# A change to a kernel

A Trainium2 kernel in raw Bass. Each change is traced through the code before it is run; then its result is given, and at the end why.

## The inputs

From the reference program:

~~~python
kernel_name = 'mk_xattn_ffn_d2_seqx_r8_ec6e37'
~~~

The reference program's inputs, by name, type and shape:

~~~text
x: float32 [4, 512, 128]
ctx_1024: float32 [4, 154, 128]
mask_BxS2_if0: int32 [4, 154]
L0_xattn_Wk: float32 [128, 128]
L0_xattn_bk: float32 [128]
L0_xattn_Wv: float32 [128, 128]
L0_xattn_bv: float32 [128]
L0_xattn_Wq: float32 [128, 128]
L0_xattn_bq: float32 [128]
L0_xattn_Woff: float32 [80, 128]
L0_xattn_boff: float32 [80]
L0_xattn_Wo: float32 [128, 128]
L0_xattn_bo: float32 [128]
L0_ffn_gate_w: float32 [32, 128]
L0_ffn_w1: float32 [32, 128, 96]
L0_ffn_w3: float32 [32, 128, 96]
L0_ffn_w2: float32 [32, 96, 128]
L0_ffn_e_bias: float32 [32]
L1_xattn_Wq: float32 [16, 128, 8]
L1_xattn_bq: float32 [16, 8]
L1_xattn_Wk: float32 [16, 128, 8]
L1_xattn_bk: float32 [16, 8]
L1_xattn_Wv: float32 [16, 128, 8]
L1_xattn_bv: float32 [16, 8]
L1_xattn_gamma: float32 [128]
L1_xattn_beta: float32 [128]
L1_ffn_gate_W: float32 [8, 128]
L1_ffn_W_gate: float32 [8, 512, 128]
L1_ffn_W_up: float32 [8, 512, 128]
L1_ffn_W_down: float32 [8, 128, 512]
~~~

## The kernel

This version passes the check below. Parts that the changes do not touch are left out, as marked.

~~~python
import math
from collections import namedtuple
from contextlib import ExitStack
import concourse.bass as bass
from concourse import mybir
F32 = mybir.dt.float32
F32R = mybir.dt.float32r
BF16 = mybir.dt.bfloat16
I32 = mybir.dt.int32
U32 = mybir.dt.uint32
ALU = mybir.AluOpType
ACT = mybir.ActivationFunctionType
AX_X = mybir.AxisListType.X
P = 128
B, S, D = 4, 512, 128
M = 154
H, HD = 16, 8
NK = 5
QT = S // P
GH = 4
NG = H // GH
HK = H * NK
CW = 162
E0, I0, K0 = 32, 96, 4
E1, F1D = 8, 512
C1 = E1 * F1D // P
SINK = 20
EPS = 1e-5
EXP_FLOOR = -87.33654
NT = B * QT
TOKENS = B * S
STEPS = NG * NK
ALL_STEPS = B * STEPS
PREP_SLOTS = 17
OH_LEAD = 2
SCATTER_FIRST = 24
POST_SLOTS = {11: [9], 12: [10], 13: [11], 14: [13], 15: [14], 16: [15], 17: [16], 18: [17, 19], 19: [20], 20: [22], 21: [23],
              22: [21]}
SCATTER_SLOT = 22
for _n in range(16):
    POST_SLOTS.setdefault(SCATTER_SLOT + _n, []).append(SCATTER_FIRST + _n)
HALVES = (slice(0, 2), slice(2, 4))
TURN_BANKS, Y_BANKS, LG_BANKS, RANK_BANKS = (0, 1), (2, 4), (3, 6), (2, 1)
POST_LAST = max(POST_SLOTS)
FILLS_AT_ONCE, SP_FILLS, BANDS_FIRST = 4, 16, 2
SLOTS_OH = 5
PT_BANK = (7, 1)
SHIFT_USES = (("xn0", 0), ("xn0", 1), ("xn0", 2), ("xn1", 0), ("xn0", 3), ("xn1", 1), ("xn1", 2))
PREP_USES = ("xnT", "qT", "off", "qhg", "tab1", "tab0", "dxT")
FIRST_TURNS = ("tab1", "xnT", "qT", "off", "tab0", "qhg", "dxT")
FIRST_BANKS = {"tab1": 0, "xnT": 3, "qT": 4, "off": 7, "tab0": 2, "qhg": 1, "dxT": 4}
FIRST_PE = ("tab1", 3, 4, 6, "tab0", 8, 15)
FIRST_ACT = (1, 2, 3, 4, 6)
FIRST_DVE = (0, 2, 5, "tab1", 7, "turns", "wrap", "place", "floor", "tab0", 15, 9, 16)
DVE_PREPS = {7: (7, "turns"), 8: ("wrap", "place"), 9: ("floor", 9)}
FIRST_POOL = (0, "tab1", "tab0", 3)
POST_USES = ("ctxT", "y", "xnT", "lg", "rank")
T0 = K0 * TOKENS // P + E0
REGION = TOKENS + P
XS_ROWS = E0 * REGION + T0 * P
PAIRS = T0 // 2
XPAIRS, YPAIRS = 6, 3
TAIL_PAIR = 8
KV_BANKS = (7, 5)
VALUE_BANKS = (6, 4)
XB0, YB0 = 12, 6
SHIFTED = (0, 1, 7, 13, 19)
SCALED = [it for it in range(1, SINK - 1) if it + 1 not in SHIFTED]
K1 = 2
CHUNKS = F1D // P
TILES = K1 * TOKENS // P + E1 - 1
PAD_ROW = K1 * TOKENS
SCALED_RESULTS = tuple((b, (1,)) for b in range(B))
LANES_MADE = 4
GATHERED = [16 * K0 * B] * QT + [0] * 2
SCATTERED = [16 * K0 * NT // 2] * 2 + [0]
XBUFS, YBUFS = 6, 3
PERIOD = 3 * NG
FRONT_FIRST, BACK_LAST = -11, 25
MAX_FIRST = -4
GATHER_FIRST, ADD_FIRST = -26, -16
Q_SLOTS = {-7: 0, -5: 1, -4: 2, -2: 3}
MAX_UNITS = []
for _g in range(NG):
    MAX_UNITS += [("max", _g, 0), ("max", _g, 1)]
    if _g >= 1:
        MAX_UNITS.append(("turn", _g - 1, 0))
    MAX_UNITS += [("max", _g, 2), ("max", _g, 3)]
MAX_UNITS.append(("turn", NG - 1, 0))
MAX_BANKS = (2, 6)
N_MAX = len(MAX_UNITS)
def slots_of(r_of_batch):
    return [(b, r_of_batch - PERIOD * b) for b in range(B)]
SIDE = {}
for _r in range(FRONT_FIRST, PERIOD * (B - 1) + BACK_LAST + 1):
    for _b in range(B):
        _q = _r - PERIOD * _b
        if _q in (3, 6, 9, 12):
            SIDE["ott", _b, _q // 3 - 1] = len(SIDE)
    for _b in range(B):
        _q = _r - PERIOD * _b
        if _q == -8:
            SIDE["xn2T", _b, 0] = len(SIDE)
        if _q in Q_SLOTS:
            SIDE["q", _b, Q_SLOTS[_q]] = len(SIDE)
        if _q == 23:
            SIDE["xn3T", _b, 0] = len(SIDE)
        if _q == 25:
            SIDE["cost", _b, 0] = len(SIDE)
SPLIT_SLOTS = [25 + n for n in range(10)] + [38 + n for n in range(5)]
EXPERT_LOADS = 8
LOAD_STEPS = [8 + 4 * n for n in range(EXPERT_LOADS)]
N_CONSTS, N_LATE = 16, 19
INDEX_STEP = 17
TABLE_IN_RANGE = "the tile table is made on the chip: row sums of tile counts bounded by the shapes, and an expert held to the last one"
Norm = namedtuple("Norm", "st mv log rstd shift")
_OUTS = [((B, S, D), "float32")]
class Steps:
    def __init__(self, eng, sem):
        self.eng, self.sem, self.n = eng, sem, 0
# ... lines 121 to 126 left out
    def link(self, ins):
        self.tick(ins)
        self.settle()
def seq_kernel(nc, a, out):
    ctx = ExitStack()
    with ctx:
        def sb(name, shape, dt=F32, where=ctx):
            return where.enter_context(nc.sbuf_tensor(name, shape, dt))
        def sem(name):
            return ctx.enter_context(nc.semaphore(name))
        PS = ctx.enter_context(nc.psum_tensor("PS", [P, 8, 512], F32))
        index = nc.dram_tensor("index", [2, HK, S], BF16).ap()
        xs = nc.dram_tensor("xs", [XS_ROWS, D], F32).ap()
        ys = nc.dram_tensor("ys", [T0 * P, D], F32).ap()
        xrows = nc.dram_tensor("xrows", [TOKENS, D], F32).ap()
        zrows = nc.dram_tensor("zrows", [PAD_ROW + TILES * P, D], F32).ap()
# ... lines 143 to 178 left out
        XR = sb("XR", [P, NT, D])
        CST = sb("CST", [P, NT, E1])
# ... lines 181 to 192 left out
        NA, NB, NC = norm("a"), norm("b"), norm("c")
# ... lines 194 to 353 left out
        INV_SQRT = 1.0 / math.sqrt(HD)
        def prep_use(b, use):
            return len(PREP_USES) * b + PREP_USES.index(use)
        def prep_turn(b, use):
            return prep_use(b, use) if b else FIRST_TURNS.index(use)
        def prep_bank(b, use):
            return PS[:, 4 if b else FIRST_BANKS[use], :]
        def table_slots(b, first, second):
            return ((first if b else "tab1", "tab1", 1), (second if b else "tab0", "tab0", 0))
        def post_use(b, use):
            return len(POST_USES) * b + POST_USES.index(use)
        def steps():
            for g in range(ALL_STEPS + STEPS + POST_LAST + 1 - STEPS):
                yield g
        def parts(g):
# ... lines 369 to 373 left out
        def _(sp):
# ... lines 375 to 412 left out
            store_index(0)
            for g in range(ALL_STEPS):
                b, n = divmod(g, STEPS)
                if n == INDEX_STEP and b + 1 < B:
# ... lines 417 to 428 left out
            sp.wait_ge(s["tables_made"], 1)
            for e in range(0, SP_FILLS, FILLS_AT_ONCE):
                _, rows = nc.values_load_multi_w_load_instructions(efilli[0:1, e:e + FILLS_AT_ONCE], [mybir.EngineType.SP], min_val=0, max_val=XS_ROWS - P,
                                                                   skip_runtime_bounds_check_because=TABLE_IN_RANGE)
                for row in rows:
# ... lines 434 to 471 left out
        def _(pool):
# ... lines 473 to 478 left out
            def prep(b, n):
                if n == 0:
                    for i in range(2):
                        if b:
                            pool.wait_ge(s["prep_ps"], prep_use(b - 1, "tab1") + 1)
                        src = cx[:, b, P + i:P + i + 32].unsqueeze(2).to_broadcast([D, 32, GH])
                        pool.tensor_copy(ctail[:, i, :].rearrange("p (r j) -> p r j", j=GH), src).then_inc(s["tails"], 1)
                if n == 3:
                    if b == 0:
                        pool.wait_ge(s["late_in"], 16 * N_LATE)
                        pool.tensor_copy(irowb[:], irow[:]).then_inc(s["consts_made"], 1)
                        pool.tensor_copy(upperb[:], upper[:]).then_inc(s["consts_made"], 1)
                        pool.memset(onesb[:], 1.0).then_inc(s["consts_made"], 1)
                        for i in range(2):
                            pool.tensor_scalar(bmask[:, i], bqk1[:, i], pcol[:, 3 + i:4 + i], None, ALU.mult).then_inc(s["consts_made"], 1)
                    pool.wait_ge(s["xn0_ready"], b + 1)
                    rows = XR[:, b * QT:(b + 1) * QT]
                    pool.tensor_tensor(rows, rows, bo[:].unsqueeze(1).to_broadcast([P, QT, D]), ALU.add).then_inc(s["bias_added"], 1)
                for i, (at, _, ch) in enumerate(table_slots(b, 11, 13)):
                    if n == at:
                        tt = T1[:, b % 2]
                        tabf, tabr = (xnT[:], qT[:]) if b else first_tabs
                        pool.wait_ge(s["tab_f"], 4 * b + 2 * i + 2)
                        c.link(pool.tensor_copy(tt[:, 0, ch], tabf))
                        pool.tensor_tensor(tabr, tabf, tt[:, 0, ch], ALU.subtract).then_inc(s["tab_split"], 1)
                        pool.wait_ge(s["tab_split"], 2 * b + i + 1)
                        c.link(pool.tensor_copy(tt[:, 1, ch], tabr))
                        pool.tensor_tensor(tt[:, 2, ch], tabr, tt[:, 1, ch], ALU.subtract).then_inc(s["tab_ready"], 1)
                        pool.wait_ge(s["tab_ready"], 2 * b + i + 1)
            def raw_scores(q):
                d = dxg[:, (q // NG) % 2, q % NG]
                if q:
                    pool.wait_ge(s["sc_in"], q)
                pool.wait_ge(s["pkr_ready"], q + 1)
                c.link(pool.tensor_tensor(sc[:], pkr[:, :, 1, :], d, ALU.mult))
                pool.tensor_tensor(sc[:], sc[:], pkr[:, :, 0, :], ALU.add).then_inc(s["sc_raw"], 1)
            def lower_scores(q):
                pool.wait_ge(s["peak_ready"], q + 1)
                pool.tensor_tensor(sc[:], sc[:], sm[:, 0, :].unsqueeze(1).to_broadcast([P, NK, QT * GH]), ALU.subtract)\
                    .then_inc(s["sc_in"], 1)
            def weights(q):
                d = dxg[:, (q // NG) % 2, q % NG]
                w = coef[:, q % 2].rearrange("p q k s -> p k s q")
                pool.wait_ge(s["share_ready"], q + 1)
                if q >= 2:
                    pool.wait_ge(s["vw_ready"], 2 * (q - 1))
                c.link(pool.tensor_tensor(w[:, :, 0, :], ee[:], sm[:, 2, :].unsqueeze(1).to_broadcast([P, NK, QT * GH]), ALU.mult))
                pool.tensor_tensor(w[:, :, 1, :], w[:, :, 0, :], d, ALU.mult).then_inc(s["coef_ready"], 1)
            def weigh_values(q, half, g):
                pool.wait_ge(s["coef_ready"], q + 1)
                pool.wait_ge(s["vv_used"], NK * (q + 1))
                pool.wait_ge(s["oh_main"], min(g + OH_LEAD + 1, ALL_STEPS))
                mine = slice(half * QT * GH // 2, (half + 1) * QT * GH // 2)
                w = coef[:, q % 2, mine].rearrange("p q k s -> p q (k s)").unsqueeze(2).to_broadcast([P, QT * GH // 2, HD, NK * 2])
                v = vv[:, q % 3, mine].rearrange("p q c k s -> p q c (k s)")
                pool.tensor_tensor(v, v, w, ALU.mult).then_inc(s["vw_ready"], 1)
            def scatter_rows(b, n):
                t, k = divmod(n, K0)
                pool.wait_ge(s["rows_made"], b + 1 if b < B - 1 else B + t // 2)
                pool.indirect_dma_start(xs[:], bass.IndirectOffsetOnAxis(ap=row0[:, QT * b + t, k:k + 1], axis=0),
                                        xn1[:, b % 2, t, :], None).then_inc(s["scattered%d" % (b % 2)], 16)
            for n in FIRST_POOL:
                prep(0, n)
            for g in steps():
                q, k = divmod(g - 2, NK)
                if k == 0 and 1 <= q < B * NG:
                    lower_scores(q - 1)
                if k == 2 and 1 <= q < B * NG:
                    weights(q - 1)
                if k == 3 and 1 <= q < B * NG:
                    weigh_values(q - 1, 0, g)
                if k == 4 and 1 <= q < B * NG:
                    weigh_values(q - 1, 1, g)
                if k == 4 and 0 <= q < B * NG - 1:
                    raw_scores(q)
                preps, posts = parts(g)
                for b, n in preps:
                    prep(b, n)
                for b, n in posts:
                    if n >= SCATTER_FIRST:
                        scatter_rows(b, n - SCATTER_FIRST)
            for n in range(QT * K0):
                scatter_rows(B - 1, n)
            for z in (V2d[:], NMp[:]):
                pool.memset(z, 0.0).then_inc(s["zeros_made"], 1)
            for b in range(B):
                pool.tensor_copy(ctailp[:, b].rearrange("p (j r) -> p j r", j=GH),
                                 cx[:, b, P + 1:P + 33].unsqueeze(1).to_broadcast([D, GH, 32])).then_inc(s["tails"], 1)
            pads = Kb2[:].rearrange("p b g (j m) -> p (b g j) m", j=GH)
            pool.memset(pads[:, :, M - P:].bitcast(F32), 0.0).then_inc(s["zeros_made"], 1)
            pool.wait_ge(s["key_sums"], 4 * B)
            pool.wait_ge(s["kbd_ready"], 4 * B)
            pool.tensor_copy(pads[:, :, 0:M - P], Kbd[:].rearrange("p b g j m -> p (b g j) m")[:, :, P:M].bitcast(F32)).then_inc(s["zeros_made"], 1)
            pool.wait_ge(s["yrows_made"], 1)
            for j in range(YB0 // 2):
                pool.wait_ge(s["tile_out%d" % j], 16 * (PAIRS // YPAIRS))
            def gather_results(b, n):
                if b:
                    pool.wait_ge(s["x2_ready"], b)
                t = n // 2
                for k in range(n % 2 * 2, n % 2 * 2 + 2):
                    pool.indirect_dma_start(yb[:, b % 2, t, k, :], None, ys[:],
                                            bass.IndirectOffsetOnAxis(ap=yrow0[:, QT * b + t, k:k + 1], axis=0))\
                        .then_inc(s["gathered%d" % t], 16)
            def add_results(b, n):
                y = yb[:, b % 2]
                if n < 2:
                    half = slice(2 * n, 2 * n + 2)
                    for t in (2 * n, 2 * n + 1):
                        pool.wait_ge(s["gathered%d" % t], 16 * K0 * (b + 1))
                    w = w0all[:, b * QT + 2 * n:b * QT + 2 * n + 2].unsqueeze(3).to_broadcast([P, 2, K0, D])
                    c.link(pool.tensor_tensor(y[:, half], y[:, half], w, ALU.mult))
                    c.link(pool.tensor_tensor(y[:, half, 0:2], y[:, half, 0:2], y[:, half, 2:4], ALU.add))
                else:
                    c.link(pool.tensor_tensor(y[:, :, 0], y[:, :, 0], y[:, :, 1], ALU.add))
                    rows = XR[:, b * QT:(b + 1) * QT]
                    pool.tensor_tensor(rows, rows, y[:, :, 0], ALU.add).then_inc(s["x2_ready"], 1)
            def add_beta(b):
                rows = XR[:, b * QT:(b + 1) * QT]
                pool.wait_ge(s["xn2_ready"], b + 1)
                pool.tensor_tensor(rows, rows, beta[:].unsqueeze(1).to_broadcast([P, QT, D]), ALU.add).then_inc(s["beta_added"], 1)
            def add_attention(b):
                rows = XR[:, b * QT:(b + 1) * QT]
                pool.wait_ge(s["att_normed"], b + 1)
                pool.tensor_tensor(att[:, b % 2], att[:, b % 2], gamma[:].unsqueeze(1).to_broadcast([P, QT, D]), ALU.mult)\
                    .then_inc(s["att_scaled"], 1)
                pool.wait_ge(s["att_scaled"], b + 1)
                pool.wait_ge(s["beta_added"], b + 1)
                pool.tensor_tensor(rows, rows, att[:, b % 2], ALU.add).then_inc(s["x3_ready"], 1)
            def split_expert(n):
                high, low, raw = ((wg1h, wg1l, wg1r), (wu1h, wu1l, wu1r))[n // E1]
                cols = slice(n % E1 * F1D, (n % E1 + 1) * F1D)
                if n == 0:
                    pool.wait_ge(s["expert_in"], 32)
                if n % 5 == 0:
                    pool.wait_ge(s["ot_ps"], NG * (n // 5 + 1))
                pool.tensor_copy(high[:, cols], raw[:, cols]).then_inc(s["experts1_split"], 1)
                pool.wait_ge(s["experts1_split"], 2 * n + 1)
                pool.tensor_tensor(low[:, cols], raw[:, cols], high[:, cols].bitcast(F32), ALU.subtract).then_inc(s["experts1_split"], 1)
            for n in range(2 * QT):
                gather_results(0, n)
            for r in range(PERIOD + GATHER_FIRST, PERIOD * (B - 1) + BACK_LAST + 1):
                for b in range(B):
                    q = r - PERIOD * b
                    if q == -6:
                        add_beta(b)
                    if b and 0 <= q - GATHER_FIRST < 2 * QT:
                        gather_results(b, q - GATHER_FIRST)
                    if b and 0 <= q - ADD_FIRST < 3:
                        add_results(b, q - ADD_FIRST)
                    if q == 17 and b < B - 1:
                        add_attention(b)
                if r in SPLIT_SLOTS:
                    split_expert(SPLIT_SLOTS.index(r))
            split_expert(2 * E1 - 1)
            pool.wait_ge(s["xrows_out"], 16 * B)
            def gather(i):
                if i >= XBUFS:
                    pool.wait_ge(s["xg_ps"], i - XBUFS + 1)
                pool.indirect_dma_start(xg[:, i % XBUFS, :], None, xrows[:],
                                        bass.IndirectOffsetOnAxis(ap=tok[:, i:i + 1], axis=0)).then_inc(s["gathered%d" % (i % XBUFS)], 16)
            def scatter(i):
                pool.wait_ge(s["yo_ready"], i + 1)
                pool.indirect_dma_start(zrows[:], bass.IndirectOffsetOnAxis(ap=dst[:, i:i + 1], axis=0),
                                        yo[:, i % YBUFS, :], None).then_inc(s["scattered%d" % (i % YBUFS)], 16)
# ... lines 644 to 652 left out
        def _(act):
# ... lines 654 to 657 left out
                act.activation(nrm.rstd[:, ts], nrm.log[:, ts], ACT.Exp, scale=-0.5).then_inc(s["rs" + x], 1)
            def norm_apply(nrm, src, to, b, use):
                act.wait_ge(s["shifts_ready"], SHIFT_USES.index((use, b)) + 1)
                for t in range(QT):
                    last = act.activation(to[:, t, :], src[:, t, :], ACT.Identity, bias=nrm.shift[:, t:t + 1], scale=nrm.rstd[:, t:t + 1])
                return last
            def prep(b, n):
                rows = XR[:, b * QT:(b + 1) * QT]
                if n == 1:
                    deviation(NA, "0", b + 1)
                if n == 2:
                    norm_apply(NA, rows, xn0, b, "xn0").then_inc(s["xn0_ready"], 1)
                if n == 3:
                    act.wait_ge(s["prep_ps"], prep_turn(b, "xnT") + 1)
                    act.wait_ge(s["tab_ready"], 2 * b)
                    act.copy(xnT[:], prep_bank(b, "xnT")).then_inc(s["prep_read"], 1)
                if n == 4:
                    act.wait_ge(s["prep_ps"], prep_turn(b, "qT") + 1)
                    act.activation(qT[:], prep_bank(b, "qT"), ACT.Identity, bias=bcol[:, 0:1]).then_inc(s["prep_read"], 1)
                if n == 6:
                    act.wait_ge(s["prep_ps"], prep_turn(b, "off") + 1)
                    act.activation(v0[:], prep_bank(b, "off")[0:HK], ACT.Identity, bias=bcol[0:HK, 1:2]).then_inc(s["prep_read"], 1)
            def keys(i):
                act.wait_ge(s["k_ps"], i + 1)
                for j in range(2):
                    g = 2 * (i % 2) + j
                    src, bias = PS[:, KV_BANKS[i % 2], j * 256:j * 256 + M], bqk1[:, 1, g:g + 1]
                    act.activation(ktmp[:, i, j, :], src, ACT.Identity, bias=bias)
                    last = act.activation(khi[:, i, j, :], src, ACT.Identity, bias=bias)
                last.then_inc(s["k_ev"], 1)
            def spread_band(n):
                i, j = n // 2, GH // 2 + n % 2
                b, gs_ = i // 2, slice(i % 2 * 2, i % 2 * 2 + 2)
                act.wait_ge(s["key_sums"], 2 * i + 1)
                act.mul(Kbd[:, b, gs_, j, 0:M], ktmp[:, i], pcol[:, 8 + j:9 + j]).then_inc(s["kbd_ready"], 1)
            def fill_ends(n):
                first = SP_FILLS + n * FILLS_AT_ONCE
                _, rows = nc.values_load_multi_w_load_instructions(efilli[0:1, first:first + FILLS_AT_ONCE], [mybir.EngineType.Activation],
                                                                   min_val=0, max_val=XS_ROWS - P,
                                                                   skip_runtime_bounds_check_because=TABLE_IN_RANGE)
                for row in rows:
                    act.dma_start(xs[bass.ds(row, P)], nil[:]).then_inc(s["fill_out"], 16)
            def values(b):
                act.wait_ge(s["v_ps"], b + 1)
                act.copy(V1[:, b], PS[:, VALUE_BANKS[b % 2], :]).then_inc(s["v_ev"], 1)
            def post(b, n):
                if n == 9:
                    act.wait_ge(s["post_ps"], post_use(b, "ctxT") + 1)
                    act.mul(ctxT[:], PS[:, 0, :], 0.5).then_inc(s["post_read"], 1)
                if n == 13:
                    deviation(NB, "1", b + 1)
                if n == 14:
                    if b >= 2:
                        act.wait_ge(s["scattered%d" % (b % 2)], 16 * QT * K0 * (b // 2))
                    norm_apply(NB, XR[:, b * QT:(b + 1) * QT], xn1[:, b % 2], b, "xn1").then_inc(s["xn1_ready"], 1)
                if n == 15:
                    act.wait_ge(s["post_ps"], post_use(b, "xnT") + 1)
                    act.copy(xn1T[:], PS[:, 0, :]).then_inc(s["post_read"], 1)
                if n == 16:
                    act.wait_ge(s["post_ps"], post_use(b, "lg") + 1)
                    act.activation(rsc[:], PS[:, 3, 0:QT * E0].rearrange("p (t e) -> p t e", t=QT), ACT.Exp, scale=-1.0)\
                       .then_inc(s["post_read"], 1)
                    act.wait_ge(s["post_read"], post_use(b, "lg") + 1)
                    logs.link(act.activation(rsc[:], rsc[:], ACT.Ln, bias=pcol[:, 6:7]))
                    act.activation(rsc[:], rsc[:], ACT.Exp, scale=-1.0).then_inc(s["scored"], 1)
            def last_post():
                first = len(POST_USES) * (B - 1)
                for h, ts in enumerate(HALVES):
                    cols = slice(ts.start * P, ts.stop * P)
                    act.wait_ge(s["post_ps"], first + h + 1)
                    act.mul(ctxT[:, cols], PS[:, TURN_BANKS[h], cols], 0.5).then_inc(s["post_read"], 1)
                for h, ts in enumerate(HALVES):
                    deviation(NB, "1", B + h, ts)
                for h, ts in enumerate(HALVES):
                    cols = slice(ts.start * P, ts.stop * P)
                    act.wait_ge(s["post_ps"], first + 4 + h + 1)
                    act.copy(xn1T[:, cols], PS[:, TURN_BANKS[h], cols]).then_inc(s["post_read"], 1)
                for h, ts in enumerate(HALVES):
                    act.wait_ge(s["post_ps"], first + 6 + h + 1)
                    lg = PS[:, LG_BANKS[h], ts.start * E0:ts.stop * E0].rearrange("p (t e) -> p t e", e=E0)
                    logs.link(act.activation(rsc[:, ts], lg, ACT.Exp, scale=-1.0))
                    logs.link(act.activation(rsc[:, ts], rsc[:, ts], ACT.Ln, bias=pcol[:, 6:7]))
                    act.activation(rsc[:, ts], rsc[:, ts], ACT.Exp, scale=-1.0).then_inc(s["scored"], 1)
                for i in range(6):
                    keys(i)
            def tail_one_hot(g):
                slot = g % SLOTS_OH
                tail = oh[:, slot, GH, :]
                act.wait_ge(s["oh_in%d" % slot], 32 * (g // SLOTS_OH + 1))
                logs.link(act.activation(tail, tail, ACT.Abs, bias=pcol[:, 1:2], scale=-1.0))
                act.activation(tail, tail, ACT.Relu, bias=pcol[:, 6:7], scale=-1.0).then_inc(s["oh_tail"], 1)
            act.preload_act_table_set("natural_log_exp_and_others")
            act.wait_ge(s["consts_in"], 16 * N_CONSTS)
            for n in FIRST_ACT:
                prep(0, n)
            for g in range(OH_LEAD):
                tail_one_hot(g)
            for g in steps():
                if g < ALL_STEPS:
                    act.wait_ge(s["g_ps"], g + 1)
                    if g >= 2:
                        act.wait_ge(s["pt_ps"], g - 1)
                    act.copy(gs[:, g % 2, :], PS[:, 5 + g % 2, :]).then_inc(s["g_ev"], 1)
                m = g - 2
                if 0 <= m < ALL_STEPS:
                    q, k = m // NK, m % NK
                    if k == 0 and q >= 3:
                        act.wait_ge(s["comb_done"], q - 2)
                    act.wait_ge(s["pt_used"], m + 1)
                    pt = PS[:, PT_BANK[m % 2], :].rearrange("p (q v s c) -> p v s q c", q=QT * GH, v=2, s=2)
                    act.copy(vv[:, q % 3, :, :, k, :], pt[:, 1].rearrange("p s q c -> p q c s")).then_inc(s["vv_used"], 1)
                if g > NK and g % NK == 3 and g < ALL_STEPS + NK:
                    q = g // NK - 1
                    act.wait_ge(s["sc_in"], q + 1)
                    act.activation(ee[:], sc[:], ACT.Exp, scale=0.5 * INV_SQRT).then_inc(s["sc_exp"], 1)
                if g + OH_LEAD < ALL_STEPS:
                    tail_one_hot(g + OH_LEAD)
                preps, posts = parts(g)
                for b, n in preps:
                    prep(b, n)
                for b, n in posts:
                    post(b, n)
            last_post()
            act.preload_act_table_set("silu_and_others")
            act.wait_ge(s["tables_made"], 1)
            for b in range(2):
                fill_ends(b)
                values(b)
            for i in (6, 7):
                fill_ends(i - 4)
                keys(i)
                values(i - 4)
            def copy_pair(m):
                act.wait_ge(s["x0_ps"], m + 1)
                if m >= 2:
                    act.wait_ge(s["gu_ps"], m - 1)
                act.copy(xT0[:, m % 2, :], PS[:, 0, 0:2 * P]).then_inc(s["xT0_ready"], 1)
            def tail_values(b):
                bank = PS[:, KV_BANKS[b % 2], :]
                act.wait_ge(s["v_ps"], B + b + 1)
                act.wait_ge(s["zeros_made"], 1)
                for j in range(GH):
                    w = slice(32 * j, 32 * j + 32)
                    last = act.copy(V2d[w, b, :, w], bank[w].rearrange("p (g j c) -> p g j c", g=NG, j=GH)[:, :, j, :])
                last.then_inc(s["v_ev"], 1)
            copy_pair(0)
            for m in range(PAIRS + 2):
                if m + 1 < PAIRS:
                    copy_pair(m + 1)
                if m < PAIRS:
                    act.wait_ge(s["gu_ps"], m + 1)
                    if m >= 2:
                        act.wait_ge(s["h0_ready"], m - 1)
                    act.activation(s0[:, m % 2], PS[0:I0, 1 + m % 2, 0:2 * P], ACT.Silu).then_inc(s["s0_ready"], 1)
                if m >= 2:
                    u = m - 2
                    act.wait_ge(s["y0_ready"], u + 1)
                    act.dma_start(ys[2 * u * P:(2 * u + 2) * P].rearrange("(i p) d -> p i d", i=2),
                                  y0[:, 2 * (u % YPAIRS):2 * (u % YPAIRS) + 2, :]).then_inc(s["tile_out%d" % (u % YPAIRS)], 16)
                if m >= BANDS_FIRST and (m - BANDS_FIRST) % 2 == 0 and (m - BANDS_FIRST) // 2 < 4 * B:
                    spread_band((m - BANDS_FIRST) // 2)
                if m == TAIL_PAIR:
                    tail_values(0)
            act.preload_act_table_set("natural_log_exp_and_others")
            for b in range(1, B):
                tail_values(b)
            def query(b, g):
                u = NG * b + g
                act.wait_ge(s["side_ps"], SIDE["q", b, g] + 1)
                if b == 0:
                    if g == 0:
                        act.wait_ge(s["consts_made"], 9)
                    else:
                        act.wait_ge(s["side_read"], SIDE["q", 0, g - 1] + 1)
                    act.activation(qhi[:, u % 2, :], PS[:, 4, :], ACT.Identity, bias=bmask[:, 0, g:g + 1], scale=pcol[:, 3:4])\
                       .then_inc(s["q_made"], 1)
                else:
                    if u >= NG + 2:
                        act.wait_ge(s["q_made"], u - 1)
                    act.activation(qtmp[:, u % 2, :], PS[:, 4, :], ACT.Identity, bias=bqk1[:, 0, g:g + 1])
                    act.activation(qhi[:, u % 2, :], PS[:, 4, :], ACT.Identity, bias=bmask[:, 0, g:g + 1], scale=pcol[:, 3:4])\
                       .then_inc(s["side_read"], 1)
            def exponentials(b, g, part):
                u = NG * b + g
                if part == 0:
                    if u >= 1:
                        act.wait_ge(s["ot_ps"], u)
                    act.wait_ge(s["s_b"], u + 1)
                    act.activation(Ex[:, 2:4, :], PS[:, 0:2, :], ACT.Exp, scale=INV_SQRT).then_inc(s["e_b"], 1)
                    act.wait_ge(s["s_c"], u + 1)
                    act.activation(Ex2[:], PS[:, 5, :], ACT.Exp, scale=INV_SQRT).then_inc(s["e_c"], 1)
                if part == 1:
                    act.wait_ge(s["s_a"], u + 1)
                    act.activation(Ex[:, 0:2, :], PS[:, 0:2, :], ACT.Exp, scale=INV_SQRT).then_inc(s["e_a"], 1)
                if part == 2:
                    act.wait_ge(s["ot_ps"], u + 1)
                    if u >= 1:
# ... lines 855 to 930 left out
        def _(dve):
# ... lines 932 to 1020 left out
            def post(b, n):
                rows = XR[:, b * QT:(b + 1) * QT]
                if n == 11:
                    dve.wait_ge(s["post_ps"], post_use(b, "y") + 1)
                    dve.wait_ge(s["bias_added"], b + 1)
                    dve.tensor_tensor(rows, rows, PS[:, 2, :].rearrange("p (t d) -> p t d", t=QT), ALU.add).then_inc(s["post_read"], 1)
                    dve.wait_ge(s["post_read"], post_use(b, "y") + 1)
                    norm_stats(c, NB, rows, "var1")
                if n == 14:
                    norm_shift(NB, "1", b + 1)
                if n == 17:
                    dve.wait_ge(s["scored"], b + 1)
                    c.link(dve.tensor_tensor(rbi[:], rsc[:], eb0[:].unsqueeze(1).to_broadcast([P, QT, E0]), ALU.add))
                    for t in range(QT):
                        last = dve.max(rmx[:, t, :], rbi[:, t, :])
                    c.link(last)
                if n == 19:
                    for t in range(QT):
                        last = dve.max_index(rix[:, t, :], rmx[:, t, :], rbi[:, t, :])
                    c.link(last)
                    c.link(dve.tensor_copy(rif[:], rix[:]))
                    c.link(dve.tensor_tensor(roh[:], irow[:, 0:E0].unsqueeze(1).unsqueeze(1).to_broadcast([P, QT, K0, E0]),
                                             rif[:, :, 0:K0].unsqueeze(3).to_broadcast([P, QT, K0, E0]), ALU.is_equal))
                if n == 20:
                    with nc.allow_low_precision("sums of zeros and ones, at most one"):
                        dve.reduce_sum(rmask[:, 0:QT, :], roh[:].rearrange("p t k e -> p t e k"), AX_X).then_inc(s["mask_ready"], 1)
                if n == 21:
                    w = w0all[:, b * QT:(b + 1) * QT, :]
                    c.link(dve.tensor_tensor(rtmp[:], roh[:], rsc[:].unsqueeze(2).to_broadcast([P, QT, K0, E0]), ALU.mult))
                    c.link(dve.reduce_sum(w, rtmp[:], AX_X))
                    c.link(dve.reduce_sum(rsum[:, 0, :], w, AX_X))
                    c.link(dve.reciprocal(rsum[:, 1, :], rsum[:, 0, :]))
                    c.tick(dve.tensor_tensor(w, w, rsum[:, 1, :].unsqueeze(2).to_broadcast([P, QT, K0]), ALU.mult))
                if n == 23:
                    dve.wait_ge(s["post_ps"], post_use(b, "rank") + 1)
                    rank = PS[:, 3, P:P + (QT + 1) * E0].rearrange("p (t e) -> p t e", e=E0)
                    c.link(dve.tensor_tensor(rpos[:], rank[:, 0:QT, :], efill[:].unsqueeze(1).to_broadcast([P, QT, E0]), ALU.add))
                    dve.tensor_tensor(efill[:], efill[:], rank[:, QT, :], ALU.add).then_inc(s["post_read"], 1)
                    c.link(dve.tensor_tensor(rtmp[:], roh[:], rpos[:].unsqueeze(2).to_broadcast([P, QT, K0, E0]), ALU.mult))
                    mine = slice(b * QT, (b + 1) * QT)
                    c.link(dve.reduce_sum(rowf[:, mine, :], rtmp[:], AX_X))
                    dve.tensor_copy(row0[:, mine, :], rowf[:, mine, :]).then_inc(s["rows_made"], 1)
                    c.tick(dve.tensor_copy(chosen[:, mine, :], rif[:, :, 0:K0]))
            def last_post():
                b, first = B - 1, len(POST_USES) * (B - 1)
                rows = XR[:, b * QT:(b + 1) * QT]
                dve.wait_ge(s["bias_added"], B)
                for h, ts in enumerate(HALVES):
                    dve.wait_ge(s["post_ps"], first + 2 + h + 1)
                    o = PS[:, Y_BANKS[h], ts.start * P:ts.stop * P].rearrange("p (t d) -> p t d", d=D)
                    c.link(dve.tensor_tensor(rows[:, ts], rows[:, ts], o, ALU.add))
                    for t in range(ts.start, ts.stop):
                        last = dve.bn_stats(NB.st[:, t, :], rows[:, t, :])
                    c.link(last)
                    for t in range(ts.start, ts.stop):
                        last = dve.bn_aggr(NB.mv[:, t, :], NB.st[:, t, :])
                    last.then_inc(s["var1"], 1)
                dve.wait_ge(s["scattered%d" % (b % 2)], 16 * QT * K0 * (b // 2))
                for h, ts in enumerate(HALVES):
                    dve.wait_ge(s["rs1"], B + h)
                    for t in range(ts.start, ts.stop):
                        last = dve.tensor_scalar(xn1[:, b % 2, t, :], rows[:, t, :], NB.mv[:, t, 0:1], NB.rstd[:, t:t + 1],
                                                 ALU.subtract, ALU.mult)
                    last.then_inc(s["xn1_ready"], 1)
                c.tick(dve.memset(tsum[:], 0.0))
                def chosen_experts(h, ts):
                    shape = [P, 2, K0, E0]
                    dve.wait_ge(s["scored"], B + h)
                    c.link(dve.tensor_tensor(rbi[:, ts], rsc[:, ts], eb0[:].unsqueeze(1).to_broadcast([P, 2, E0]), ALU.add))
                    for t in range(ts.start, ts.stop):
                        last = dve.max(rmx[:, t, :], rbi[:, t, :])
                    c.link(last)
                    for t in range(ts.start, ts.stop):
                        last = dve.max_index(rix[:, t, :], rmx[:, t, :], rbi[:, t, :])
                    c.link(last)
                    c.link(dve.tensor_copy(rif[:, ts], rix[:, ts]))
                    c.link(dve.tensor_tensor(roh[:, ts], irow[:, 0:E0].unsqueeze(1).unsqueeze(1).to_broadcast(shape),
                                             rif[:, ts, 0:K0].unsqueeze(3).to_broadcast(shape), ALU.is_equal))
                def masks(ts):
                    with nc.allow_low_precision("sums of zeros and ones, at most one"):
                        dve.reduce_sum(rmask[:, ts, :], roh[:, ts].rearrange("p t k e -> p t e k"), AX_X).then_inc(s["mask_ready"], 1)
                def rows_of(h, ts):
                    mine = slice(b * QT + ts.start, b * QT + ts.stop)
                    dve.wait_ge(s["post_ps"], first + 8 + h + 1)
                    rank = PS[:, RANK_BANKS[h], 0:(QT + 1) * E0].rearrange("p (t e) -> p t e", e=E0)
                    c.link(dve.tensor_tensor(rpos[:, ts], rank[:, ts, :], efill[:].unsqueeze(1).to_broadcast([P, 2, E0]), ALU.add))
                    c.link(dve.tensor_tensor(rtmp[:, ts], roh[:, ts], rpos[:, ts].unsqueeze(2).to_broadcast([P, 2, K0, E0]), ALU.mult))
                    c.link(dve.reduce_sum(rowf[:, mine, :], rtmp[:, ts], AX_X))
                    dve.tensor_copy(row0[:, mine, :], rowf[:, mine, :]).then_inc(s["rows_made"], 1)
                    c.tick(dve.tensor_copy(chosen[:, mine, :], rif[:, ts, 0:K0]))
                    return rank
                chosen_experts(0, HALVES[0])
                masks(HALVES[0])
                chosen_experts(1, HALVES[1])
                masks(HALVES[1])
                rows_of(0, HALVES[0])
                rank = rows_of(1, HALVES[1])
                c.link(dve.tensor_tensor(efill[:], efill[:], rank[:, QT, :], ALU.add))
                dve.tensor_copy(efilli[:], efill[0:1]).then_inc(s["tables_made"], 1)
# ... lines 1120 to 1147 left out
            LAST = B * NG - 1
# ... lines 1149 to 1158 left out
            def last_combine():
# ... lines 1160 to 1166 left out
                c.link(dve.tensor_tensor(w[:, :, 1, :], w[:, :, 0, :], d, ALU.mult))
                dve.wait_ge(s["vv_used"], ALL_STEPS)
                g = LAST % NG
                for ts in HALVES:
# ... lines 1171 to 1186 left out
            for g in steps():
                if g + OH_LEAD < ALL_STEPS:
                    one_hot(g + OH_LEAD)
                m = g - 2
                q, k = divmod(m, NK)
                if 0 <= m < ALL_STEPS:
                    dve.wait_ge(s["pt_ps"], m + 1)
                    if k == 0 and q:
# ... lines 1195 to 1206 left out
                if k == 3 and 2 <= q < B * NG:
                    combine(q - 2)
                if m == ALL_STEPS:
                    last_scores()
                    combine(LAST - 1)
# ... lines 1212 to 1556 left out
        def _(pe):
# ... lines 1558 to 1561 left out
            def prep(b, n):
                if n == 3:
                    prep_free(b, "xnT")
                    bank = prep_bank(b, "xnT")
                    pe.wait_ge(s["xn0_ready"], b + 1)
                    for t in range(QT):
                        last = pe.transpose(bank[:, t * P:(t + 1) * P], xn0[:, t, :], ident[:])
                    last.then_inc(s["prep_ps"], 1)
                if n == 4:
                    prep_free(b, "qT")
                    bank = prep_bank(b, "qT")
                    pe.matmul(bank, wq0[:], xnT[:], start=True, stop=True).then_inc(s["prep_ps"], 1)
                if n == 8:
                    prep_free(b, "qhg")
                    bank = prep_bank(b, "qhg")
                    for t in range(QT):
                        o = bank[:, t * P:(t + 1) * P]
                        last = pe.matmul(o, xnT[:, t * P:(t + 1) * P], wq0[:], start=True, stop=True)
                    last.then_inc(s["prep_ps"], 1)
                if n == 6:
                    prep_free(b, "off")
                    bank = prep_bank(b, "off")
                    pe.matmul(bank[0:HK], woff[:], qT[:], start=True, stop=True).then_inc(s["prep_ps"], 1)
                for at, use, ch in table_slots(b, 10, 12):
                    if n == at:
                        prep_free(b, use)
                        bank = prep_bank(b, use)
                        if ch:
                            pe.wait_ge(s["tails"], 2 * b + 2)
                        for i in range(2):
                            rows = ctail[:, i, :] if ch else cx[:, b, i:i + P]
                            o = bank[:, i * 2 * D:(i + 1) * 2 * D]
                            last = pe.matmul(o, rows, wkv[:], start=True, stop=(i == 0))
                        there = vtail[:, 1, :] if ch else vrow[:, 1:1 + P]
                        last = pe.matmul(o, there, bkv[:], start=False, stop=True)
                        last.then_inc(s["prep_ps"], 1)
                if n == 15:
                    prep_free(b, "dxT")
                    bank = prep_bank(b, "dxT")
                    pe.wait_ge(s["index_ready"], b + 1)
                    for t in range(QT):
                        last = pe.transpose(bank[:, t * HK:(t + 1) * HK], dxf[:, t * P:(t + 1) * P], ident[0:HK, 0:HK])
                    last.then_inc(s["prep_ps"], 1)
            def keys(i):
                b, n = divmod(i, 2)
                if i == 0:
                    pe.wait_ge(s["vv_used"], ALL_STEPS)
                if i >= 2:
                    pe.wait_ge(s["k_ev"], i - 1)
                for j in range(2):
                    g = 2 * n + j
                    last = pe.matmul(PS[:, KV_BANKS[i % 2], j * 256:j * 256 + M], wk1[:, g * P:(g + 1) * P], cx[:, b, 1:1 + M],
                                     start=True, stop=True)
                last.then_inc(s["k_ps"], 1)
            def values(b):
                if b >= 2:
                    pe.wait_ge(s["v_ev"], b - 1)
                bank = PS[:, VALUE_BANKS[b % 2], :]
                pe.matmul(bank, cx[:, b, 1:1 + P], wv1[:], start=True, stop=False)
                pe.matmul(bank, vrow[:, 1:1 + P], bv1[:], start=False, stop=True).then_inc(s["v_ps"], 1)
            def post(b, n):
                if n == 9:
                    pe.wait_ge(s["comb_done"], NG * (b + 1))
                    for t in range(QT):
                        last = pe.transpose(PS[:, 0, t * P:(t + 1) * P], ctok[:, t, :], ident[:])
                    last.then_inc(s["post_ps"], 1)
                if n == 10:
                    if b == 0:
                        pe.wait_ge(s["late_in"], 16 * N_LATE)
                    pe.wait_ge(s["post_read"], post_use(b, "ctxT") + 1)
                    for t in range(QT):
                        last = pe.matmul(PS[:, 2, t * P:(t + 1) * P], ctxT[:, t * P:(t + 1) * P], wo[:], start=True, stop=True)
                    last.then_inc(s["post_ps"], 1)
                if n == 15:
                    pe.wait_ge(s["xn1_ready"], b + 1)
                    for t in range(QT):
                        last = pe.transpose(PS[:, 0, t * P:(t + 1) * P], xn1[:, b % 2, t, :], ident[:])
                    last.then_inc(s["post_ps"], 1)
                if n == 16:
                    pe.wait_ge(s["post_read"], post_use(b, "xnT") + 1)
                    for t in range(QT):
                        last = pe.matmul(PS[:, 3, t * E0:(t + 1) * E0], xn1T[:, t * P:(t + 1) * P], gw0[:], start=True, stop=True)
                    last.then_inc(s["post_ps"], 1)
                if n == 22:
                    pe.wait_ge(s["mask_ready"], b + 1)
                    if b == 0:
                        pe.wait_ge(s["consts_made"], 7)
                    pe.matmul(PS[:, 3, P:P + (QT + 1) * E0], upperb[:], rmask[:].rearrange("p t e -> p (t e)"), start=True, stop=False,
                              skip_group_check=True)
                    for t in range(QT):
                        o = PS[:, 3, P + (t + 1) * E0:P + (QT + 1) * E0].rearrange("p (t e) -> p t e", e=E0)
                        last = pe.matmul(o, onesb[:], rmask[:, t:t + 1, :].to_broadcast([P, QT - t, E0]), start=False,
                                         stop=(t == QT - 1), skip_group_check=True)
                    last.then_inc(s["post_ps"], 1)
            def last_post():
                b, first = B - 1, len(POST_USES) * (B - 1)
                for h, ts in enumerate(HALVES):
                    pe.wait_ge(s["comb_done"], NG * B + h)
                    for t in range(ts.start, ts.stop):
                        last = pe.transpose(PS[:, TURN_BANKS[h], t * P:(t + 1) * P], ctok[:, t, :], ident[:])
                    last.then_inc(s["post_ps"], 1)
                for h, ts in enumerate(HALVES):
                    pe.wait_ge(s["post_read"], first + h + 1)
                    for t in range(ts.start, ts.stop):
                        last = pe.matmul(PS[:, Y_BANKS[h], t * P:(t + 1) * P], ctxT[:, t * P:(t + 1) * P], wo[:], start=True, stop=True)
                    last.then_inc(s["post_ps"], 1)
                for h, ts in enumerate(HALVES):
                    pe.wait_ge(s["xn1_ready"], B + h)
                    for t in range(ts.start, ts.stop):
                        last = pe.transpose(PS[:, TURN_BANKS[h], t * P:(t + 1) * P], xn1[:, b % 2, t, :], ident[:])
                    last.then_inc(s["post_ps"], 1)
                for h, ts in enumerate(HALVES):
                    pe.wait_ge(s["post_read"], first + 2 + h + 1)
                    for t in range(ts.start, ts.stop):
                        last = pe.matmul(PS[:, LG_BANKS[h], t * E0:(t + 1) * E0], xn1T[:, t * P:(t + 1) * P], gw0[:], start=True, stop=True)
                    last.then_inc(s["post_ps"], 1)
                keys(0)
                for h, ts in enumerate(HALVES):
                    pe.wait_ge(s["mask_ready"], B + h)
                    end = QT + 1 if h else ts.stop
                    rank = PS[:, RANK_BANKS[h], 0:(QT + 1) * E0].rearrange("p (t e) -> p t e", e=E0)
                    pe.matmul(rank[:, ts.start:end], upperb[:], rmask[:, ts.start:end], start=True, stop=False, skip_group_check=True)
                    for t in range(ts.stop if h else ts.start + 1):
                        at = max(t + 1, ts.start)
                        last = pe.matmul(rank[:, at:end], onesb[:], rmask[:, t:t + 1, :].to_broadcast([P, end - at, E0]), start=False,
                                         stop=(t == (ts.stop if h else ts.start + 1) - 1), skip_group_check=True)
                    last.then_inc(s["post_ps"], 1)
                for i in range(1, 6):
                    keys(i)
            def sample(g):
                b, n = divmod(g, STEPS)
                slot = g % SLOTS_OH
                o = PS[:, 5 + g % 2, :]
                if n == 0:
                    pe.wait_ge(s["t2_ready"], b + 1)
                    pe.wait_ge(s["tab_ready"], 2 * b + 2)
                if g >= 2:
                    pe.wait_ge(s["g_ev"], g - 1)
                pe.wait_ge(s["oh_tail"], g + 1)
                for p in range(3):
                    pe.matmul(o, T2[:, b % 2, p, n // NK, :], oh[:, slot, GH, :], start=(p == 0), stop=False, skip_group_check=True)
                pe.wait_ge(s["oh_main"], g + 1)
                for p in range(3):
                    for j in range(GH):
                        h = GH * (n // NK) + j
                        last = pe.matmul(o[32 * j:32 * j + 32, :], T1[:, b % 2, p, 0, 32 * h:32 * h + 32], oh[:, slot, j, :],
                                         start=False, stop=(p == 2), skip_group_check=True)
                last.then_inc(s["g_ps"], 1)
            def turn_samples(m):
                pe.wait_ge(s["g_ev"], m + 1)
                if m >= 2:
                    pe.wait_ge(s["vv_used"], m - 1)
                for t in range(QT):
                    last = pe.transpose(PS[:, PT_BANK[m % 2], t * P:(t + 1) * P], gs[:, m % 2, t * P:(t + 1) * P], ident[:])
                last.then_inc(s["pt_ps"], 1)
            for n in FIRST_PE:
                prep(0, n)
            pe.wait_ge(s["prep_read"], prep_use(0, "dxT") + 1)
            for g in steps():
                if g < ALL_STEPS:
                    sample(g)
                if 1 <= g <= ALL_STEPS:
                    turn_samples(g - 1)
                preps, posts = parts(g)
                for b, n in preps:
                    prep(b, n)
                for b, n in posts:
                    post(b, n)
            last_post()
            pe.wait_ge(s["table_ready"], 1)
            for v in range(2):
                last = pe.transpose(PS[0:1, 1, v * P:(v + 1) * P], ttab[:, v:v + 1], ident[:])
            last.then_inc(s["columns_turned"], 1)
            for b in range(2):
                values(b)
            for i in (6, 7):
                keys(i)
                values(i - 4)
            pe.wait_ge(s["tables_made"], 2)
            pe.wait_ge(s["experts0_in"], 32 * EXPERT_LOADS)
            def turn_pair(m):
                if m >= 1:
                    pe.wait_ge(s["xT0_ready"], m)
                pe.wait_ge(s["tile_in%d" % (m % XPAIRS)], 32 * (m // XPAIRS + 1))
                for i in (2 * m, 2 * m + 1):
                    last = pe.transpose(PS[:, 0, (i % 2) * P:(i % 2 + 1) * P], x0[:, i % XB0, :], ident[:])
                last.then_inc(s["x0_ps"], 1)
            def tail_values(b):
                bank = PS[:, KV_BANKS[b % 2], :]
                pe.wait_ge(s["v_ev"], B + max(b - 1, 0))
                pe.wait_ge(s["tails"], 2 * B + b + 1)
                pe.matmul(bank, ctailp[:, b], wv1[:], start=True, stop=False)
                pe.matmul(bank, vtailp[:], bv1[:], start=False, stop=True).then_inc(s["v_ps"], 1)
            pe.wait_ge(s["k_ev"], 2 * B)
            def experts_of(m):
                _, e = nc.values_load_multi_w_load_instructions(tabi[0:1, 1, 2 * m:2 * m + 4], [mybir.EngineType.PE], min_val=0, max_val=E0 - 1,
# ... lines 1758 to 1968 left out
def _layout(x, ctx_1024, mask_BxS2_if0, **w):
# ... lines 1970 to 1992 left out
    a["locrow"] = np.tile(np.arange(S, dtype=f), (HK, 1))
    a["lower"] = np.tile(np.tril(np.ones((E1, E1), f), -1).reshape(1, -1), (P, 1))
    a["irow"] = np.tile(np.arange(P, dtype=f), (P, 1))
# ... lines 1996 to 2000 left out
    a["vtailp"] = np.tile(v[:, P + 1:P + 33], (1, GH))
# ... lines 2002 to 2007 left out
    a["bq0"] = np.tile(w["L0_xattn_bq"][None], (P, 1))
    inside = np.stack([v[0, 0:P], a["vtail"].reshape(2, P)[0]], 1)
    a["bkvp"] = np.where(inside[:, :, None] > 0, a["bkv"][0], f(0))
    a["bo"] = np.tile(w["L0_xattn_bo"][None], (P, 1))
# ... lines 2012 to 2023 left out
    a["gamma"] = np.tile(w["L1_xattn_gamma"][None], (P, 1))
    a["beta"] = np.tile(w["L1_xattn_beta"][None], (P, 1))
    a["gw0"] = w["L0_ffn_gate_w"].T
    a["eb0"] = np.tile(w["L0_ffn_e_bias"][None], (P, 1))
# ... lines 2028 to 2031 left out
    a["ebase"] = np.tile(REGION * np.arange(E0, dtype=f), (P, 1))
# ... lines 2033 to 2038 left out
    a["mask"] = np.tile(mask_BxS2_if0[None], (HK, 1, 1))
    a["x"] = x
    return {k: np.ascontiguousarray(m) for k, m in a.items()}
def kernel(**inputs):
# ... lines 2043 to 2047 left out
    aps = {k: nc.dram_tensor("in_" + k, m.shape, mybir.dt.from_np(m.dtype), kind="ExternalInput").ap()
           for k, m in arrays.items()}
    out = nc.dram_tensor("out_0", _OUTS[0][0], F32, kind="ExternalOutput").ap()
# ... lines 2051 to 2054 left out
~~~

## The check

Each version is built for the chip and then run in the instruction-level simulator with its race detector on. The run must end, and the outputs must be finite and agree with the reference within bounds. A version can fail by a data race, a semaphore race, a deadlock, NaN or inf, wrong values, a read of memory that it has not written, or a refusal by the build. The simulator fills memory that was never written with NaN and refuses most reads of bytes that still belong to an earlier tile. The race detector takes semaphore waits and drains, with what follows from them, as order. Queue order serves between TensorE's matmuls and transposes, except in the row-tile case below; on another engine it does not order a compute instruction's write after an earlier compute instruction's read, whatever the distance. It also counts as data races, when nothing orders them, two engines on one PSUM bank and 32-partition quadrant, reads included; two matmuls from different row tiles of one tiling mode into one bank and quadrant; and two Pool instructions in which different Q7 cores both read or both write the same 16 partitions, the cores being counted from each operand's start partition. A wait on an engine's compute instruction covers its earlier compute instructions. Most reads of SBUF or PSUM bytes last written under another tensor's name are refused, padding included.

## Change 1, to the kernel above

~~~diff
--- before.py
+++ after.py
@@ -573,7 +573,7 @@
             for j in range(YB0 // 2):
                 pool.wait_ge(s["tile_out%d" % j], 16 * (PAIRS // YPAIRS))
             def gather_results(b, n):
-                if b:
+                if b > 1:
                     pool.wait_ge(s["x2_ready"], b)
                 t = n // 2
                 for k in range(n % 2 * 2, n % 2 * 2 + 2):
~~~

### Trace

1. The diff has one hunk, in Pool's `gather_results(b, n)`. `if b:` becomes `if b > 1:`, so the eight calls for batch 1 no longer execute `pool.wait_ge(s["x2_ready"], 1)`. The buffer touched is `yb[:, 1]`, the DRAM source is `ys`, the offsets come from `yrow0`, and the semaphores are `gathered0` to `gathered3` and `x2_ready`. No shape, index or increment changes.

2. Issue order on Pool, by hand. `for n in range(2 * QT): gather_results(0, n)` issues n = 0..7. With t = n // 2 and two k per call, that is 16 indirect DMAs, four per t, each adding 16. Batch 0 therefore brings each `gathered<t>` to 16·4 = 64. The r loop then starts at `PERIOD + GATHER_FIRST` = 12 - 26 = -14. For b = 1, q = r - 12 = -26 and q - GATHER_FIRST = 0, so `gather_results(1, 0)` runs in the very first trip. Trips r = -14..-7 issue n = 0..7.

3. Is there another Pool wait between the two groups? At r = -14..-7, `add_beta(0)` needs q = -6, which is r = -6, later. `add_results(1, 0)` needs q = -16, which is r = -4, later. `add_attention` needs q = 17. `split_expert` starts at r = 25. For b = 2, q = r - 24 = -26 gives r = -2, later. Nothing else waits, so after the change the 16 DMAs of batch 1 go out straight behind batch 0's 16.

4. Does batch 1 overwrite batch 0's rows? The destination is `yb[:, b % 2, t, k, :]`: slot 0 for batch 0, slot 1 for batch 1. They are disjoint as printed. `ys` is only read, after the `tile_out` waits, which precede both groups, and `yrow0` is covered by `yrows_made`. The gathered bytes therefore bring no visible data conflict. Whether a left-out line uses slot 1 earlier cannot be seen.

5. Who consumes batch 0? On Pool, `add_results` is called only under `if b and ...`, so never for batch 0. Yet the old text waited for `x2_ready` ≥ 1 before batch 1's gathers, which come before Pool's own first increment at n = 2 of `add_results(1, ...)`. The passing kernel ends, so another engine raises `x2_ready` for batch 0; its lines are left out. Its sum needs batch 0's gathered rows, and the only completion semaphores on those DMAs are `gathered0` to `gathered3`, whose batch 0 count is 64.

6. Can a wait at 64 be met by different increments? Before the change, batch 1's increments on `gathered<t>` came only after `x2_ready` ≥ 1, hence after batch 0's consumer had passed its waits. Now up to 8 DMAs per semaphore are in flight, worth 128. Take t = 0: three batch 0 DMAs landed (48) plus one of batch 1 (16) also makes 64, while one k row of batch 0 is still absent. The Trainium skill, in its DMA page, says DMAs on one engine or queue are not ordered in completion and that two in flight on one semaphore can fill each other's count. Pool issue order does not help.

7. Is Pool's own wait harmed? `add_results(1, n)` waits for `gathered<t>` ≥ 16·4·2 = 128, the total of both groups, and batch 2's gathers come after `x2_ready` ≥ 2. That value takes batch 0's increment and Pool's own increment for batch 1, so both earlier groups are consumed. Batches 2 and 3 keep their separation, with counts of 192 and 256 reached cleanly.

8. Could it hang instead? One wait is removed and every increment remains, so all thresholds are still reached. `x2_ready` still totals one per batch. Bounds and operands are as before.

9. Weighing: the ambiguity at the 64 count on `gathered0` to `gathered3` exists on any schedule, since nothing orders batch 1's increments after batch 0's waits. A stale or racing read of `yb[:, 0]` would follow from the same cause and ranks second. The consumer's wait itself lies in left-out lines, which leaves some doubt. The forecast is a semaphore race on `gathered<t>` between the gathers of batches 0 and 1.

Verdict before the run: it fails with a semaphore race (chance of passing: 8 in 100).

### Result

The version failed with a semaphore race.

~~~text
SemaphoreRace: DVE (I-7101) waits for semaphore $176 gathered0 >= 64, which can be met by Pool (I-1928) (incremented it to 16), Pool (I-1931) (incremented it to 32), Pool (I-1934) (incremented it to 48), Pool (I-1937) (incremented it to 64) and also by Pool (I-1934) (incremented it to 48), Pool (I-1937) (incremented it to 64), Pool (I-1976) (incremented it to 80), Pool (I-1979) (incremented it to 96): on hardware the wait may pass after either.
~~~

## Trying a fix

Step 6 found this fault. DVE's `gathered0` >= 64 counts batch 0's I-1928 to I-1937; batch 1's I-1976 and I-1979 can replace I-1928 and I-1931. Batch 1's increments must follow batch 0's, likewise on `gathered1` to `gathered3`; DVE need not have passed its wait.

~~~diff
--- before.py
+++ after.py
@@ -577,4 +577,6 @@
                     pool.wait_ge(s["x2_ready"], b)
                 t = n // 2
+                if b == 1 and n % 2 == 0:
+                    pool.wait_ge(s["gathered%d" % t], 16 * K0)
                 for k in range(n % 2 * 2, n % 2 * 2 + 2):
                     pool.indirect_dma_start(yb[:, b % 2, t, k, :], None, ys[:],
~~~

Pool sees all 64 of batch 0 on each `gathered<t>` before adding more, so the DVE wait has one set of increments. The early gathers still skip `x2_ready`. Pool's batch 1 increment of `x2_ready` now leans on `add_beta(0)`, whose `xn2_ready` wait likely follows the first increment. An unseen reader of memory under `yb[:, 1]` remains a smaller risk. No count changes, and all waits can be met. Chance of passing: 85 in 100.

The patched version passed the check.

The pass confirms that Pool's wait for 64 closes the race on all four semaphores; the patched version was not run on a chip. It cures the fault and keeps batch 1's gathers free of `x2_ready`, but gives up having both batches' DMAs in flight on one `gathered<t>`. Separate semaphores for batch 1, with `add_results` and every later count on `gathered<t>` adjusted, would keep that. The part of `xn2_ready` rests on left-out lines; the run reported no race on `x2_ready`.

## Why change 1 failed

The deciding rule is in the Trainium skill's DMA page: DMAs are not bound to complete in issue order, and two in flight on one semaphore can fill each other's count. Before the change, `pool.wait_ge(s["x2_ready"], b)` kept batch 1's increments behind the consumer's waits, if, as is likely, it raises `x2_ready` after them. A chip would be exposed too: DVE could read rows of `yb[:, 0]` that have not landed (not run on a chip).

The trace in hindsight. Steps 2, 3 and 6 decided it, and they hold. Step 6 mixed three batch 0 DMAs with one of batch 1 (48 + 16); the message shows two and two, the same fault. Step 5 inferred a consumer on another engine from left-out lines; the message settles that doubt by naming DVE. Step 9's second fault, a stale read of `yb[:, 0]`, has the same cause. The patched version closes both: an increment is also safe when it is ordered after the increments that the wait counted, even if DVE has not yet passed its wait.

To carry over. When a wait before a group of DMAs is removed or narrowed, check that the new group's increments still come after the previous group's on the same semaphore, or after the consumer's wait for them; separate destination buffers do not keep a shared count unambiguous.
